# A change to a kernel

A Trainium2 kernel in Tile for eight cores. Each change is traced through the code before it is run; then its result is given, and at the end why.

## The inputs

From the reference program:

~~~python
kernel_name = 'mk_conv_attn_hybrid_d2_conv_nhwc512_r2_369eb1'
~~~

The reference program's inputs, by name, type and shape, before any split over the cores:

~~~text
x: bfloat16 [8, 32, 32, 256]
L0_conv_w_qkv: bfloat16 [256, 768]
L0_conv_q_gamma: bfloat16 [32]
L0_conv_q_beta: bfloat16 [32]
L0_conv_k_gamma: bfloat16 [32]
L0_conv_k_beta: bfloat16 [32]
L1_attn_w_qkv: bfloat16 [768, 256]
L1_attn_w_agg: bfloat16 [256, 256]
L1_attn_b_agg: bfloat16 [256]
L1_ffn_gate_weight: bfloat16 [1, 256, 8]
L1_ffn_experts: bfloat16 [8, 256, 256]
~~~

## The kernel

This version passes the check below.

~~~python
import contextlib
import ml_dtypes
import numpy as np
import concourse.bass as bass
from concourse import mybir
from concourse.libnrt import get_dma_mask_from_physical, logical_to_physical_core_id
from concourse.libnrt import PhysicalAddress
F32 = mybir.dt.float32
BF = mybir.dt.bfloat16
I32 = mybir.dt.int32
ALU = mybir.AluOpType
ACT = mybir.ActivationFunctionType
AX = mybir.AxisListType
def input_shard_spec():
    return {"x": (("core_a", "core_b", "hbm"), None, None, None)}
def ub(ap, axis, n):
    a = ap.unsqueeze(axis)
    shape = list(a.shape)
    shape[axis] = n
    return a.broadcast_to(shape)
def flat(ap):
    return ap.rearrange("p a b -> p (a b)")
def kernel(tc, ins, outs):
    nc = tc.nc
    bf = ml_dtypes.bfloat16
    x_in = ins["x"]
    out = outs[0]
    eye = np.eye(128, dtype=np.float32)
    cen = np.kron(np.eye(4), np.eye(32) - 1.0 / 32)
    hm = np.kron(np.eye(4), np.ones((32, 1)) / 32)
    g8 = np.kron(np.eye(16), np.ones((8, 8)) / 8)
    blk = np.kron(np.eye(4), np.ones((32, 32)) / 1024)
    eidx_np = np.tile(np.arange(1, 9, dtype=np.float32)[None, None, :], (128, 8, 1)).reshape(128, 64)
    pm = np.stack([(np.arange(128) // 32) % 2 == 0, (np.arange(128) // 32) % 2 == 1], axis=1)
    sel2 = np.zeros((128, 2))
    sel2[32, 0] = 1.0
    sel2[96, 1] = 1.0
    offb = np.full((128, 8), 1e30)
    for t in range(8):
        offb[8 * t : 8 * t + 8, t] = 0.0
    cb_np = np.concatenate([eye, cen, hm, sel2], axis=1).astype(bf)
    cf_np = np.concatenate([g8, blk, eidx_np, eye, offb, pm], axis=1).astype(np.float32)
    shifts = [27, 24, 21, 18, 15, 12, 9]
    offs_np = np.zeros((128, len(shifts), 8, 7), np.int32)
    for i, s in enumerate(shifts):
        offs_np[:, i, :, :] = (np.arange(1, 8) << s)[None, None, :]
    offs_np = offs_np.reshape(128, -1)
    cf_d = nc.inline_tensor(cf_np, "cf_tab")
    cb_d = nc.inline_tensor(cb_np, "cb_tab")
    of_d = nc.inline_tensor(offs_np, "of_tab")
    with contextlib.ExitStack() as st:
        cp = st.enter_context(tc.tile_pool(name="cp", bufs=1))
        wk = st.enter_context(tc.tile_pool(name="wk", bufs=2))
        ep = st.enter_context(tc.tile_pool(name="ep", bufs=3))
        sgp = st.enter_context(tc.tile_pool(name="sgp", bufs=3))
        V, S, P, T = nc.vector, nc.scalar, nc.gpsimd, nc.tensor
        x_sb = cp.tile([128, 8, 256], BF, name="x_sb")
        xv = x_in.rearrange("b h w c -> (b h w c)").rearrange("(p t c) -> p t c", p=128, t=8)
        cb = cp.tile([128, 262], BF, name="cb")
        nc.sync.dma_start(out=x_sb[:, 0:4, :], in_=xv[:, 0:4, :])
        nc.scalar.dma_start(out=cb[:], in_=cb_d[:, :])
        nc.sync.dma_start(out=x_sb[:, 4:8, :], in_=xv[:, 4:8, :])
        S.preload_act_table_set("natural_log_exp_and_others")
        w0 = cp.tile([128, 2, 768], BF, name="w0")
        nc.sync.dma_start(out=w0[:], in_=ins["L0_conv_w_qkv"].rearrange("(k p) e -> p k e", p=128))
        cf = cp.tile([128, 458], F32, name="cf")
        nc.sync.dma_start(out=cf[:], in_=cf_d[:, :])
        ident = cb[:, 0:128]
        cenm = cb[:, 128:256]
        hmask = cb[:, 256:260]
        gavg = cf[:, 0:128]
        blkm = cf[:, 128:256]
        eidx = cf[:, 256:320]
        ident_f = cf[:, 320:448]
        sel2 = cb[:, 260:262]
        pmask = cf[:, 456:458]
        offb = cf[0:64, 448:456]
        gb4 = cp.tile([4, 4, 32], BF, name="gb4")
        for i, k in enumerate(["L0_conv_q_gamma", "L0_conv_q_beta", "L0_conv_k_gamma", "L0_conv_k_beta"]):
            nc.sync.dma_start(out=gb4[i : i + 1, 0, :], in_=ins[k].rearrange("(o p) -> o p", o=1))
        w1n = cp.tile([128, 6, 256], BF, name="w1n")
        wan = cp.tile([128, 2, 256], BF, name="wan")
        P.tensor_copy(out=w1n[0:1, 0, 0:2], in_=w0[0:1, 0, 0:2])
        P.tensor_copy(out=wan[0:1, 0, 0:2], in_=w0[0:1, 0, 0:2])
        nc.sync.dma_start(out=w1n[:], in_=ins["L1_attn_w_qkv"].rearrange("(b p) d -> p b d", p=128))
        nc.sync.dma_start(out=wan[:], in_=ins["L1_attn_w_agg"].rearrange("(b p) d -> p b d", p=128))
        bagg = cp.tile([128, 256], BF, name="bagg")
        nc.sync.dma_start(out=bagg[:], in_=ins["L1_attn_b_agg"][:].partition_broadcast(128))
        gw = cp.tile([128, 2, 8], BF, name="gw")
        nc.sync.dma_start(out=gw[:], in_=ins["L1_ffn_gate_weight"].rearrange("o (k p) e -> p (o k) e", p=128))
        wx = cp.tile([128, 2, 8, 256], BF, name="wx")
        for k in range(2):
            P.tensor_copy(out=wx[0:1, k, 0, 0:2], in_=wan[0:1, 0, 0:2])
            nc.sync.dma_start(out=wx[:, k, :, :], in_=ins["L1_ffn_experts"][:, 128 * k : 128 * k + 128, :].rearrange("e p o -> p e o"))
        offs = cp.tile([128, 7 * 56], I32, name="offs")
        nc.sync.dma_start(out=offs[:], in_=of_d[:, :])
        warm = cp.tile([128, 512], BF, name="warm")
        V.memset(warm[:], 0.0)
        e5 = cp.tile([128, 1], F32, name="e5")
        V.memset(e5[:], 1e-5)
        ones_bf = cp.tile([128, 128], BF, name="ones_bf")
        V.memset(ones_bf[:], 1.0)
        ones_f = cp.tile([128, 128], F32, name="ones_f")
        P.memset(ones_f[:], 1.0)
        vaug = cp.tile([128, 8, 8, 64], BF, name="vaug")
        P.memset(vaug[:, :, :, 32:64], 1.0)
        x1b = cp.tile([128, 8, 256], F32, name="x1b")
        zt = [cp.tile([128, 2, 512], BF, name=f"zt{h}") for h in range(2)]
        w1t = cp.tile([128, 2, 768], BF, name="w1t")
        wat = cp.tile([128, 2, 256], BF, name="wat")
        qt = [[cp.tile([128, 512], BF, name=f"qt{g}{h}") for h in range(2)] for g in range(2)]
        kz = [[[cp.tile([128, 512], BF, name=f"kz{g}{par}{h}") for h in range(2)] for par in range(2)] for g in range(2)]
        def rstd(dst, var, scale=1.0):
            S.activation(out=dst, in_=var, func=ACT.Ln, bias=e5[:], scale=scale)
            S.activation(out=dst, in_=dst, func=ACT.Exp, scale=-0.5)
        lt = st.enter_context(tc.tile_pool(name="lt", bufs=1))
        ps = st.enter_context(tc.tile_pool(name="ps", bufs=2, space=bass.MemoryType.PSUM))
        po = st.enter_context(tc.tile_pool(name="po", bufs=2, space=bass.MemoryType.PSUM))
        pm = st.enter_context(tc.tile_pool(name="pm", bufs=2, space=bass.MemoryType.PSUM))
        def misc(shape, dt, name):
            return pm.tile(shape, dt, name=name, tag="m")
        if True:
            pre = lt
            turn = [0]
            def b1(shape, dt, name):
                turn[0] ^= 1
                if turn[0]:
                    return po.tile(shape, dt, name=name, tag="o")
                return misc(shape, dt, name)
            def b2(shape, dt, name):
                return ps.tile(shape, dt, name=name, tag="s")
            def gp_pad(alloc):
                pad = alloc([128, 512], F32, "pad")
                return pad[:]
            wps = b2([128, 2, 512], F32, "wps")
            def warmup(n, rhs=None, into=None):
                rhs = warm[:] if rhs is None else rhs
                into = wps[:, 0, :] if into is None else into
                for i in range(n):
                    T.matmul(into[:, 0 : rhs.shape[1]], lhsT=warm[:, 0:128], rhs=rhs, start=True, stop=True)
            warmup(8)
            xp = [[b1([128, 512], BF, f"xp{k}{h}") for h in range(2)] for k in range(2)]
            bst = cp.tile([128, 2, 6], F32, name="bst")
            gm0 = cp.tile([128, 2], F32, name="gm0")
            gm1 = cp.tile([128, 2, 2], F32, name="gm1")
            for h in range(2):
                for k in range(2):
                    for t in range(4 * h, 4 * h + 4):
                        T.transpose(out=xp[k][h][:, 128 * (t % 4) : 128 * (t % 4) + 128], in_=x_sb[:, t, 128 * k : 128 * k + 128], identity=ident)
                V.bn_stats(out=bst[:, h, :], in_=xp[0][h][:])
                junk = wk.tile([128, 512], BF, name="junk")
                S.activation(out=junk[:], in_=xp[1][h][:], func=ACT.Square, scale=1.0 / 32, accum_out=gm1[:, h, 1:2])
                junk2 = wk.tile([128, 512], BF, name="junk")
                S.activation(out=junk2[:], in_=xp[1][h][:], func=ACT.Copy, scale=1.0 / 1024, accum_out=gm1[:, h, 0:1])
            V.bn_aggr(out=gm0[:], in_=bst[:])
            V.scalar_tensor_tensor(out=gm0[:, 1:2], in0=gm0[:, 0:1], scalar=gm0[:, 0:1], in1=gm0[:, 1:2], op0=ALU.mult, op1=ALU.add)
            w0t = pre.tile([128, 4, 256], BF, name="w0t")
            w0c = pre.tile([128, 2, 512], BF, name="w0c")
            wtp = b2([128, 4, 256], BF, "wtp")
            for b in range(4):
                for k in range(2):
                    T.transpose(out=wtp[:, b, 128 * k : 128 * k + 128], in_=w0[:, k, 128 * b : 128 * b + 128], identity=ident)
            V.tensor_copy(out=w0t[:, 0:2, :], in_=wtp[:, 0:2, :])
            V.tensor_copy(out=w0t[:, 2:4, :], in_=wtp[:, 2:4, :])
            warmup(4, flat(x_sb[:, 6:8, :]))
            gp = b2([128, 2, 2], F32, "gp")
            T.matmul(gp[:, 0, :], lhsT=gavg, rhs=gm0[:], start=True, stop=True)
            for h in range(2):
                T.matmul(gp[:, 1, :], lhsT=gavg, rhs=gm1[:, h, :], start=h == 0, stop=h == 1)
            wcp = b2([128, 2, 512], F32, "wcp")
            for k in range(2):
                for b in range(4):
                    T.matmul(wcp[:, k, 128 * b : 128 * b + 128], lhsT=w0t[:, b, 128 * k : 128 * k + 128], rhs=cenm, start=True, stop=True)
            gs = cp.tile([128, 2, 2], F32, name="gs")
            V.tensor_copy(out=gs[:], in_=gp[:])
            gvar = cp.tile([128, 2], F32, name="gvar")
            for k in range(2):
                V.scalar_tensor_tensor(out=gvar[:, k : k + 1], in0=gs[:, k, 0:1], scalar=gs[:, k, 0:1], in1=gs[:, k, 1:2], op0=ALU.mult, op1=ALU.subtract)
            V.tensor_scalar(out=gvar[:], in0=gvar[:], scalar1=-1.0, scalar2=0.0, op0=ALU.mult, op1=ALU.max)
            grs = cp.tile([128, 2], F32, name="grs")
            rstd(grs[:], gvar[:])
            gnb = cp.tile([128, 2], F32, name="gnb")
            V.scalar_tensor_tensor(out=gnb[:], in0=gs[:, :, 0], scalar=-1.0, in1=grs[:], op0=ALU.mult, op1=ALU.mult)
            S.activation(out=w0c[:, 0, :], in_=wcp[:, 0, :], func=ACT.Copy)
            S.activation(out=w0c[:, 1, :], in_=wcp[:, 1, :], func=ACT.Copy)
            xn = [[pre.tile([128, 512], BF, name=f"xn{k}{h}") for h in range(2)] for k in range(2)]
            for h in range(2):
                for k in range(2):
                    if (h, k) == (1, 0):
                        S.activation(out=xn[k][h][:], in_=xp[k][h][:], func=ACT.Identity, scale=grs[:, k : k + 1], bias=gnb[:, k : k + 1])
                    else:
                        V.tensor_scalar(out=xn[k][h][:], in0=xp[k][h][:], scalar1=grs[:, k : k + 1], scalar2=gnb[:, k : k + 1], op0=ALU.mult, op1=ALU.add)
            warmup(6, flat(w0t[:, 2:4, :]), into=gp_pad(b1))
            P.tensor_copy(out=gb4[:, 1:4, :], in_=ub(gb4[:, 0, :], 1, 3))
            gbp = b1([128, 4], F32, "gbp")
            T.matmul(gbp[:], lhsT=gb4[:].rearrange("p a b -> p (a b)"), rhs=ident[0:4, 0:4], start=True, stop=True)
            gbf = cp.tile([128, 4], F32, name="gbf")
            V.tensor_copy(out=gbf[:], in_=gbp[:])
            mgk = cp.tile([128, 128], F32, name="mgk")
            P.tensor_scalar(out=mgk[:], in0=blkm, scalar1=gbf[:, 2:3], scalar2=None, op0=ALU.mult)
            mbk = cp.tile([128, 128], F32, name="mbk")
            P.tensor_scalar(out=mbk[:], in0=blkm, scalar1=gbf[:, 3:4], scalar2=None, op0=ALU.mult)
            bqb = cp.tile([128, 128], BF, name="bqb")
            P.tensor_scalar(out=bqb[:], in0=ones_bf[:], scalar1=gbf[:, 1:2], scalar2=None, op0=ALU.mult)
            vv = pre.tile([128, 8, 256], BF, name="vv", tag="E1")
            kr = pre.tile([128, 8, 256], BF, name="kr", tag="E0")
            qc = pre.tile([128, 2, 1024], BF, name="qc", tag="E2")
            qs = pre.tile([128, 2, 1024], BF, name="qs", tag="E3")
            ks = pre.tile([128, 2, 1024], BF, name="ks", tag="K")
            def by_channel(c0, h):
                pp = b1([128, 512], F32, "qp")
                for k in range(2):
                    T.matmul(pp[:], lhsT=w0c[:, k, c0 : c0 + 128], rhs=xn[k][h][:], start=k == 0, stop=k == 1)
                return pp
            for h in range(2):
                for g in range(2):
                    pp = by_channel(256 + 128 * g, h)
                    S.activation(out=ks[:, g, 512 * h : 512 * h + 512], in_=pp[:], func=ACT.Square)
            def variances(dst, sq):
                vp_ = b1([128, 8, 8], F32, "vp_")
                for t in range(8):
                    for g in range(2):
                        T.matmul(vp_[:, t, 4 * g : 4 * g + 4], lhsT=sq[:, g, 128 * t : 128 * t + 128], rhs=hmask, start=True, stop=True)
                rstd(dst[:], vp_[:])
            def kv_step(tp):
                kvp = b2([128, 2, 512], F32, "kvp")
                for j in range(2):
                    t = 2 * tp + j
                    h, o = t // 4, 128 * (t % 4)
                    for k in range(2):
                        T.matmul(kvp[:, j, 0:256], lhsT=xn[k][h][:, o : o + 128], rhs=w0c[:, k, 256:512], start=k == 0, stop=k == 1)
                    for k in range(2):
                        T.matmul(kvp[:, j, 256:512], lhsT=xn[k][h][:, o : o + 128], rhs=w0[:, k, 512:768], start=k == 0, stop=k == 1)
                sl = slice(2 * tp, 2 * tp + 2)
                S.activation(out=vv[:, sl, :], in_=kvp[:, :, 256:512], func=ACT.Copy)
                V.tensor_tensor(
                    out=kr[:, sl, :].rearrange("p t (h d) -> p t h d", d=32),
                    in0=kvp[:, :, 0:256].rearrange("p t (h d) -> p t h d", d=32),
                    in1=ub(krs[:, sl, :], 3, 32),
                    op=ALU.mult,
                )
            def q_step(g, h):
                pp = by_channel(128 * g, h)
                hs = slice(512 * h, 512 * h + 512)
                V.tensor_copy(out=qc[:, g, hs], in_=pp[:])
                S.activation(out=qs[:, g, hs], in_=pp[:], func=ACT.Square)
            krs = cp.tile([128, 8, 8], F32, name="krs")
            q_step(0, 0)
            variances(krs, ks)
            kv_step(0)
            kv_step(1)
            q_step(1, 0)
            kv_step(2)
            kv_step(3)
            q_step(0, 1)
            q_step(1, 1)
            sv = b1([128, 256], F32, "sv")
            for t in range(8):
                T.matmul(sv[:], lhsT=ones_bf[:], rhs=vv[:, t, :], start=t == 0, stop=t == 7)
            svm = cp.tile([128, 2, 128], F32, name="svm")
            V.tensor_tensor(out=svm[:], in0=sv[:].rearrange("p (g e) -> p g e", g=2), in1=ub(mbk[:], 1, 2), op=ALU.mult)
            dp = b2([128, 2, 128], F32, "dp")
            for g in range(2):
                for t in range(8):
                    T.matmul(dp[:, g, :], lhsT=kr[:, t, 128 * g : 128 * g + 128], rhs=vv[:, t, 128 * g : 128 * g + 128], start=t == 0, stop=t == 7)
            bd = cp.tile([128, 2, 128], BF, name="bd")
            bdf = cp.tile([128, 2, 128], F32, name="bdf")
            V.tensor_tensor(out=bdf[:], in0=dp[:], in1=ub(mgk[:], 1, 2), op=ALU.mult)
            V.tensor_tensor(out=bd[:], in0=bdf[:], in1=svm[:], op=ALU.add)
            bdq = cp.tile([128, 2, 128], BF, name="bdq")
            V.tensor_scalar(out=bdq[:], in0=bd[:], scalar1=gbf[:, 0:1], scalar2=None, op0=ALU.mult)
            qrs = cp.tile([128, 8, 8], F32, name="qrs")
            variances(qrs, qs)
            for k in range(2):
                wp = b2([128, 1024], BF, "wp")
                for b in range(6):
                    T.transpose(out=wp[:, 128 * b : 128 * b + 128], in_=w1n[:, b, 128 * k : 128 * k + 128], identity=ident)
                for b in range(2):
                    T.transpose(out=wp[:, 768 + 128 * b : 896 + 128 * b], in_=wan[:, b, 128 * k : 128 * k + 128], identity=ident)
                S.activation(out=w1t[:, k, :], in_=wp[:, 0:768], func=ACT.Copy)
                S.activation(out=wat[:, k, :], in_=wp[:, 768:1024], func=ACT.Copy)
            x1 = pre.tile([128, 8, 256], F32, name="x1", tag="X")
            z1 = pre.tile([128, 8, 256], BF, name="z1")
            st1 = cp.tile([128, 8, 6], F32, name="st1")
            mv1 = cp.tile([128, 8, 2], F32, name="mv1")
            rs1 = cp.tile([128, 8], F32, name="rs1")
            nm1 = cp.tile([128, 8], F32, name="nm1")
            def out_step(tp):
                ox = b2([128, 2, 2, 256], F32, "ox") if tp < 2 else None
                sl = slice(2 * tp, 2 * tp + 2)
                for j in range(2):
                    t = 2 * tp + j
                    if tp < 2:
                        oxa, oxb = ox[:, 0, j, :], ox[:, 1, j, :]
                    else:
                        o1 = misc([128, 2, 256], F32, "o1")
                        oxa, oxb = o1[:, 0, :], o1[:, 1, :]
                    for g in range(2):
                        gsl = slice(128 * g, 128 * g + 128)
                        T.matmul(oxb[:, gsl], lhsT=ident, rhs=x_sb[:, t, gsl], start=True, stop=False)
                        T.matmul(oxb[:, gsl], lhsT=bqb[:], rhs=bd[:, g, :], start=False, stop=True)
                        T.matmul(oxa[:, gsl], lhsT=qc[:, g, 128 * t : 128 * t + 128], rhs=bdq[:, g, :], start=True, stop=True)
                    if tp >= 2:
                        V.tensor_tensor(
                            out=x1[:, t, :].rearrange("p (h d) -> p h d", d=32),
                            in0=oxa.rearrange("p (h d) -> p h d", d=32),
                            in1=ub(qrs[:, t, :], 2, 32),
                            op=ALU.mult,
                        )
                        V.tensor_tensor(out=x1[:, t, :], in0=x1[:, t, :], in1=oxb, op=ALU.add)
                if tp < 2:
                    V.tensor_tensor(
                        out=x1[:, sl, :].rearrange("p t (h d) -> p t h d", d=32),
                        in0=ox[:, 0, :, :].rearrange("p t (h d) -> p t h d", d=32),
                        in1=ub(qrs[:, sl, :], 3, 32),
                        op=ALU.mult,
                    )
                    V.tensor_tensor(out=x1[:, sl, :], in0=x1[:, sl, :], in1=ox[:, 1, :, :], op=ALU.add)
                for t in (2 * tp, 2 * tp + 1):
                    V.bn_stats(out=st1[:, t, :], in_=x1[:, t, :])
                for t in (2 * tp, 2 * tp + 1):
                    V.bn_aggr(out=mv1[:, t, :], in_=st1[:, t, :])
                rstd(rs1[:, sl], mv1[:, sl, 1])
                if tp < 3:
                    V.scalar_tensor_tensor(out=nm1[:, sl], in0=mv1[:, sl, 0], scalar=-1.0, in1=rs1[:, sl], op0=ALU.mult, op1=ALU.mult)
                for t in (2 * tp, 2 * tp + 1):
                    if tp < 3:
                        S.activation(out=z1[:, t, :], in_=x1[:, t, :], func=ACT.Identity, scale=rs1[:, t : t + 1], bias=nm1[:, t : t + 1])
                    else:
                        V.tensor_scalar(out=z1[:, t, :], in0=x1[:, t, :], scalar1=mv1[:, t, 0:1], scalar2=rs1[:, t : t + 1], op0=ALU.subtract, op1=ALU.mult)
                P.tensor_tensor(out=x1b[:, sl, :], in0=x1[:, sl, :], in1=ub(bagg[:], 1, 2), op=ALU.add)
            def proj(b, h):
                pp = misc([128, 512], F32, "pp")
                for k in range(2):
                    T.matmul(pp[:], lhsT=w1t[:, k, 128 * b : 128 * b + 128], rhs=zt[h][:, k, :], start=k == 0, stop=k == 1)
                return pp
            def q_out(g, h, eng):
                pp = proj(g, h)
                if eng is S:
                    S.activation(out=qt[g][h][:], in_=pp[:], func=ACT.Copy)
                else:
                    V.tensor_copy(out=qt[g][h][:], in_=pp[:])
            def k_out(g, h, engs):
                pp = proj(2 + g, h)
                for par in range(2):
                    if engs[par] is S:
                        S.activation(out=kz[g][par][h][:], in_=pp[:], func=ACT.Copy, scale=pmask[:, par : par + 1])
                    else:
                        V.tensor_scalar(out=kz[g][par][h][:], in0=pp[:], scalar1=pmask[:, par : par + 1], scalar2=None, op0=ALU.mult)
            def v_step(tp):
                vp = misc([128, 2, 256], F32, "vp")
                for j in range(2):
                    t = 2 * tp + j
                    for k in range(2):
                        T.matmul(vp[:, j, :], lhsT=zt[t // 4][:, k, 128 * (t % 4) : 128 * (t % 4) + 128], rhs=w1t[:, k, 512:768], start=k == 0, stop=k == 1)
                V.tensor_copy(out=vaug[:, 2 * tp : 2 * tp + 2, :, 0:32], in_=vp[:].rearrange("p t (h d) -> p t h d", d=32))
            def turn1(h, eng):
                zp = misc([128, 2, 512], BF, "zp")
                for j in range(4):
                    for k in range(2):
                        T.transpose(out=zp[:, k, 128 * j : 128 * j + 128], in_=z1[:, 4 * h + j, 128 * k : 128 * k + 128], identity=ident)
                if eng is S:
                    S.activation(out=zt[h][:], in_=zp[:], func=ACT.Copy)
                else:
                    V.tensor_copy(out=zt[h][:], in_=zp[:])
            warmup(6, flat(kr[:, 6:8, :]), into=gp_pad(b1))
            out_step(0)
            out_step(1)
            wq = gp_pad(b1)
            warmup(6, flat(z1[:, 0:2, :]), into=wq)
            turn1(0, S)
            q_out(0, 0, S)
            k_out(0, 0, (S, V))
            v_step(0)
            v_step(1)
            warmup(6, zt[0][:, 0, :], into=wq)
            out_step(2)
            out_step(3)
            turn1(1, V)
            k_out(0, 1, (V, V))
            v_step(2)
            v_step(3)
        sat = [cp.tile([128, 2, 512], BF, name=f"sat{h}") for h in range(2)]
        x2 = lt.tile([128, 8, 256], F32, name="x2", tag="X")
        z2 = lt.tile([128, 8, 256], BF, name="z2", tag="K")
        st2 = cp.tile([128, 8, 6], F32, name="st2")
        mv2 = cp.tile([128, 8, 2], F32, name="mv2")
        rs2 = cp.tile([128, 8], F32, name="rs2")
        nm2 = cp.tile([128, 8], F32, name="nm2")
        z2t = [cp.tile([128, 2, 512], BF, name=f"z2t{h}") for h in range(2)]
        yy = lt.tile([128, 8, 8, 256], BF, name="yy")
        kk = cp.tile([128, 8, 8], F32, name="kk")
        inv_s = float(1.0 / np.sqrt(32.0))
        def scores(qh, g, pr, kt):
            sp = ps.tile([128, 2, 512], F32, name="sp", tag="s")
            for j in range(2):
                r = 64 * j
                T.matmul(
                    sp[:, j, :],
                    lhsT=kz[g][pr][kt // 4][r : r + 64, 128 * (kt % 4) : 128 * (kt % 4) + 128],
                    rhs=qt[g][qh][r : r + 64, :],
                    start=True,
                    stop=True,
                    tile_position=(r, 0),
                )
            return sp
        steps = [(qh, g, pr, kt) for qh in range(2) for g in range(2) for pr in range(2) for kt in range(8)]
        steps[0:16] = [(0, 0, pr, 4 * kh + kt) for kh in range(2) for pr in range(2) for kt in range(4)]
        hooks = [[] for _ in range(80)]
        def normalise(i):
            qh, g, pr, _ = steps[i]
            ov = ovs[qh, g, pr]
            sg = sgp.tile([128, 512], BF, name="sg")
            V.tensor_copy(out=sg[:], in_=ov[:])
            def sums():
                dn = misc([128, 4, 2], F32, "dn")
                for o in range(4):
                    T.matmul(dn[:, o, :], lhsT=sg[:, 128 * o : 128 * o + 128], rhs=sel2, start=True, stop=True)
                rc = wk.tile([128, 4, 2], F32, name="rc")
                V.reciprocal(out=rc[:], in_=dn[:])
                rx = wk.tile([128, 8, 64], BF, name="rx")
                V.tensor_copy(out=rx[:], in_=ub(flat(rc[:]), 2, 64))
                def spread():
                    rb = misc([128, 512], F32, "rb")
                    for o in range(4):
                        T.matmul(rb[:, 128 * o : 128 * o + 128], lhsT=flat(rx[:, 2 * o : 2 * o + 2, :]), rhs=ident, start=True, stop=True)
                    rbs = wk.tile([128, 512], F32, name="rbs")
                    V.tensor_copy(out=rbs[:], in_=rb[:])
                    for j in range(2):
                        r = 32 * (pr + 2 * j)
                        V.tensor_tensor(out=sat[qh][r : r + 32, g, :], in0=ov[64 * j : 64 * j + 32, :], in1=rbs[64 * j : 64 * j + 32, :], op=ALU.mult)
                hooks[i + 4].append(spread)
            hooks[i + 2].append(sums)
        ovs = {}
        def attention():
            sps = [scores(*steps[0]), scores(*steps[1])]
            for i in range(64 + 6):
                if i < 64:
                    qh, g, pr, kt = steps[i]
                    if kt == 0:
                        ov = po.tile([128, 512], F32, name="ov", tag="o")
                        ovs[qh, g, pr] = ov
                    ov = ovs[qh, g, pr]
                    e = ep.tile([128, 2, 512], BF, name="e")
                    S.activation(out=e[:], in_=sps.pop(0)[:], func=ACT.Exp, scale=inv_s)
                    if i + 2 < 64:
                        sps.append(scores(*steps[i + 2]))
                    for j in range(2):
                        h = 4 * g + pr + 2 * j
                        T.matmul(ov[64 * j : 64 * j + 64, :], lhsT=vaug[:, kt, h, :], rhs=e[:, j, :], start=kt == 0, stop=kt == 7, tile_position=(0, 64 * j))
                    if kt == 7:
                        normalise(i)
                for f in hooks[i]:
                    f()
        def agg(qh, tp):
            ap_ = misc([128, 2, 256], F32, "ap_")
            t0 = 4 * qh + 2 * tp
            for j in range(2):
                o = 128 * (2 * tp + j)
                for g in range(2):
                    T.matmul(ap_[:, j, :], lhsT=sat[qh][:, g, o : o + 128], rhs=wat[:, g, :], start=g == 0, stop=g == 1)
            sl = slice(t0, t0 + 2)
            V.tensor_tensor(out=x2[:, sl, :], in0=ap_[:], in1=x1b[:, sl, :], op=ALU.add)
            for t in (t0, t0 + 1):
                V.bn_stats(out=st2[:, t, :], in_=x2[:, t, :])
            for t in (t0, t0 + 1):
                V.bn_aggr(out=mv2[:, t, :], in_=st2[:, t, :])
        def norm2(qh, tp):
            t0 = 4 * qh + 2 * tp
            sl = slice(t0, t0 + 2)
            rstd(rs2[:, sl], mv2[:, sl, 1])
            for t in (t0, t0 + 1):
                if qh == 0 or t == t0:
                    V.tensor_scalar(out=z2[:, t, :], in0=x2[:, t, :], scalar1=mv2[:, t, 0:1], scalar2=rs2[:, t : t + 1], op0=ALU.subtract, op1=ALU.mult)
                else:
                    V.scalar_tensor_tensor(out=nm2[:, t : t + 1], in0=mv2[:, t, 0:1], scalar=-1.0, in1=rs2[:, t : t + 1], op0=ALU.mult, op1=ALU.mult)
                    S.activation(out=z2[:, t, :], in_=x2[:, t, :], func=ACT.Identity, scale=rs2[:, t : t + 1], bias=nm2[:, t : t + 1])
        def turn2(qh):
            zp2 = misc([128, 2, 512], BF, "zp2")
            for j in range(4):
                for k in range(2):
                    T.transpose(out=zp2[:, k, 128 * j : 128 * j + 128], in_=z2[:, 4 * qh + j, 128 * k : 128 * k + 128], identity=ident)
            V.tensor_copy(out=z2t[qh][:], in_=zp2[:])
        def logits(qh):
            lp = misc([128, 4, 8], F32, "lp")
            for j in range(4):
                for k in range(2):
                    T.matmul(lp[:, j, :], lhsT=z2t[qh][:, k, 128 * j : 128 * j + 128], rhs=gw[:, k, :], start=k == 0, stop=k == 1)
            V.tensor_scalar(out=kk[:, 4 * qh : 4 * qh + 4, :], in0=lp[:], scalar1=1e-6, scalar2=None, op0=ALU.max)
        def expert(t, ee, eng):
            qh, j = t // 4, t % 4
            yp = misc([128, 512], F32, "yp")
            for k in range(2):
                T.matmul(yp[:], lhsT=z2t[qh][:, k, 128 * j : 128 * j + 128], rhs=wx[:, k, 2 * ee : 2 * ee + 2, :].rearrange("p e o -> p (e o)"), start=k == 0, stop=k == 1)
            ye = yy[:, t, 2 * ee : 2 * ee + 2, :].rearrange("p e o -> p (e o)")
            if eng is V:
                V.tensor_copy(out=ye, in_=yp[:])
            else:
                S.activation(out=ye, in_=yp[:], func=ACT.Copy)
        hooks[7].append(lambda: k_out(1, 0, (V, V)))
        hooks[9].append(lambda: q_out(1, 0, V))
        hooks[11].append(lambda: k_out(1, 1, (V, V)))
        hooks[19].append(lambda: q_out(0, 1, V))
        hooks[22].append(lambda: q_out(1, 1, V))
        hooks[37].append(lambda: agg(0, 0))
        hooks[38].append(lambda: agg(0, 1))
        hooks[41].append(lambda: norm2(0, 0))
        hooks[42].append(lambda: norm2(0, 1))
        hooks[44].append(lambda: turn2(0))
        hooks[46].append(lambda: logits(0))
        todo = [(t, ee) for t in range(8) for ee in range(4)]
        for i in range(48, 60, 4):
            hooks[i].append(lambda te=todo.pop(0): expert(*te, V))
        with tc.manual_schedule(engines={mybir.EngineType.PE, mybir.EngineType.Activation}):
            attention()
            for tp in range(2):
                agg(1, tp)
                norm2(1, tp)
            turn2(1)
            logits(1)
        late = tc.high_priority(offset=-100000)
        with late:
            for te in todo:
                expert(*te, S)
        with tc.high_priority(offset=20000):
            for it in range(8):
                cs = po.tile([128, 64], F32, name="cs", tag="o")
                T.matmul(cs[:], lhsT=ones_f[:], rhs=kk[:].rearrange("p t e -> p (t e)"), start=True, stop=True)
                c1 = wk.tile([128, 8], F32, name="c1")
                V.tensor_reduce(out=c1[:], in_=cs[:].rearrange("p (t e) -> p e t", e=8), axis=AX.X, op=ALU.add)
                V.reciprocal(out=c1[:], in_=c1[:])
                V.tensor_tensor(out=kk[:], in0=kk[:], in1=ub(c1[:], 1, 8), op=ALU.mult)
                r1 = wk.tile([128, 8], F32, name="r1")
                V.tensor_reduce(out=r1[:], in_=kk[:], axis=AX.X, op=ALU.add)
                V.reciprocal(out=r1[:], in_=r1[:])
                V.tensor_tensor(out=kk[:], in0=kk[:], in1=ub(r1[:], 2, 8), op=ALU.mult)
            thr = cp.tile([128, 8], I32, name="thr")
            V.memset(thr[:], 0)
            for i, sh in enumerate(shifts):
                cand = wk.tile([128, 8, 7], I32, name="cand")
                V.tensor_tensor(out=cand[:], in0=offs[:, 56 * i : 56 * i + 56].rearrange("p (e r) -> p e r", r=7), in1=ub(thr[:], 2, 7), op=ALU.bitwise_or)
                cmp = wk.tile([128, 8, 56], BF, name="cmp")
                V.tensor_tensor(
                    out=cmp[:].rearrange("p t (e r) -> p t e r", r=7),
                    in0=ub(kk[:], 3, 7),
                    in1=ub(cand[:].bitcast(F32), 1, 8),
                    op=ALU.is_ge,
                )
                cn = po.tile([128, 56], F32, name="cn", tag="o")
                for t in range(8):
                    T.matmul(cn[:], lhsT=ones_bf[:], rhs=cmp[:, t, :], start=t == 0, stop=t == 7)
                ge = wk.tile([128, 56], F32, name="ge")
                V.tensor_scalar(out=ge[:], in0=cn[:], scalar1=127.5, scalar2=float(1 << sh), op0=ALU.is_ge, op1=ALU.mult)
                m = wk.tile([128, 8], I32, name="m")
                with nc.allow_low_precision(reason="sums of distinct powers of two are exact"):
                    V.tensor_reduce(out=m[:], in_=ge[:].rearrange("p (e r) -> p e r", r=7), axis=AX.X, op=ALU.add)
                V.tensor_tensor(out=thr[:], in0=thr[:], in1=m[:], op=ALU.bitwise_or)
        sel = cp.tile([128, 8, 8], F32, name="sel")
        V.tensor_tensor(out=sel[:], in0=kk[:], in1=ub(thr[:].bitcast(F32), 1, 8), op=ALU.is_ge)
        val = cp.tile([128, 8, 8], F32, name="val")
        V.tensor_tensor(out=val[:], in0=sel[:], in1=eidx.rearrange("p (t e) -> p t e", e=8), op=ALU.mult)
        mx = cp.tile([128, 8], F32, name="mx")
        V.tensor_reduce(out=mx[:], in_=val[:], axis=AX.X, op=ALU.max)
        V.tensor_tensor(out=sel[:], in0=sel[:], in1=kk[:], op=ALU.mult)
        V.tensor_tensor(out=val[:], in0=val[:], in1=ub(mx[:], 2, 8), op=ALU.is_equal)
        gg = cp.tile([128, 8, 8], F32, name="gg")
        V.tensor_tensor(out=gg[:], in0=sel[:], in1=val[:], op=ALU.mult)
        NP = 4
        TP = 8 // NP
        fin = [cp.tile([128, TP * 256], BF, name=f"fin{i}") for i in range(NP)]
        every = [lt.tile([128, 8, TP * 256], BF, name=f"every{i}", tag=f"E{i}") for i in range(NP)]
        for i in range(NP):
            P.memset(every[i][:], 0.0)
        ov_ = out.rearrange("b h w c -> (b h w c)").rearrange("(r p f) -> p r f", r=8, p=128)
        for t in range(8):
            dg = wk.tile([128, 8, 128], BF, name="dg")
            for e in range(8):
                if e < 5:
                    V.tensor_scalar(out=dg[:, e, :], in0=ident, scalar1=gg[:, t, e : e + 1], scalar2=None, op0=ALU.mult)
                else:
                    S.activation(out=dg[:, e, :], in_=ident, func=ACT.Copy, scale=gg[:, t, e : e + 1])
            fp = po.tile([128, 256], F32, name="fp", tag="o")
            for e in range(8):
                T.matmul(fp[:], lhsT=dg[:, e, :], rhs=yy[:, t, e, :], start=e == 0, stop=e == 7)
            i, o = t // TP, 256 * (t % TP)
            V.tensor_tensor(out=fin[i][:, o : o + 256], in0=fp[:], in1=x2[:, t, :], op=ALU.add)
        with tc.collective(replica_groups=[list(range(8))], shared_outs=[e_[:] for e_ in every], sems=NP) as cc:
            for arm in tc.SwitchCoreId([mybir.EngineType.Pool], n=128):
                rank = arm.logical % 8
                base = arm.logical - rank
                me = int(arm)
                dst = logical_to_physical_core_id(base, arm.node_id_4)
                dpa = PhysicalAddress.from_phys(dst, node_id=arm.node_id_4)
                if rank:
                    mask = get_dma_mask_from_physical(me % 128, dst)
                    for i in range(NP):
                        cc.remote_dma(every[i][:, rank, :], fin[i][:], remote_sem=cc.sems[i], pid=dpa.pnc, routing_id=dpa.rid, dma_engine_mask=mask)
                else:
                    cc.wait_entry_barrier(synchronizes=[])
                    tot = 0
                    for r in range(1, 8):
                        src = logical_to_physical_core_id(base + r, arm.node_id_4)
                        tot += bin(get_dma_mask_from_physical(src, dst)).count("1")
                    for i in range(NP):
                        cc.wait_inc(cc.sems[i], tot, acquire=[every[i][:]])
        w = TP * 256
        for i in range(NP):
            nc.sync.dma_start(out=ov_[:, 0, w * i : w * i + w], in_=fin[i][:])
        for i in range(NP):
            nc.sync.dma_start(out=ov_[:, 1:8, w * i : w * i + w], in_=every[i][:, 1:8, :])
~~~

## The check

Each version is built for the chip and then run in the instruction-level simulator with its race detector on. The run must end, and the outputs must be finite and agree with the reference within bounds. A version can fail by a data race, a semaphore race, a deadlock, NaN or inf, wrong values, a read of memory that it has not written, or a refusal by the build. The simulator fills memory that was never written with NaN and refuses most reads of bytes that still belong to an earlier tile. Tile gives a tile its slot at its first write; tiles of one tag take their slots in the order in which the code first writes them, while other ready work may be reordered; a deadlock over slots is found when the kernel is built.

## Change 1, to the kernel above

~~~diff
--- before.py
+++ after.py
@@ -138,6 +138,8 @@
                 into = wps[:, 0, :] if into is None else into
                 for i in range(n):
                     T.matmul(into[:, 0 : rhs.shape[1]], lhsT=warm[:, 0:128], rhs=rhs, start=True, stop=True)
+            man = tc.manual_schedule(engines={mybir.EngineType.PE})
+            man.__enter__()
             warmup(8)
             xp = [[b1([128, 512], BF, f"xp{k}{h}") for h in range(2)] for k in range(2)]
             bst = cp.tile([128, 2, 6], F32, name="bst")
@@ -156,23 +158,27 @@
             V.scalar_tensor_tensor(out=gm0[:, 1:2], in0=gm0[:, 0:1], scalar=gm0[:, 0:1], in1=gm0[:, 1:2], op0=ALU.mult, op1=ALU.add)
             w0t = pre.tile([128, 4, 256], BF, name="w0t")
             w0c = pre.tile([128, 2, 512], BF, name="w0c")
-            wtp = b2([128, 4, 256], BF, "wtp")
+            wtp_ = b2([128, 2, 1024], BF, "wtp")
+            wtp = wtp_[:, 0, :].rearrange("p (b c) -> p b c", b=4)
+            spare = wtp_[:, 1, :].bitcast(F32)
             for b in range(4):
                 for k in range(2):
                     T.transpose(out=wtp[:, b, 128 * k : 128 * k + 128], in_=w0[:, k, 128 * b : 128 * b + 128], identity=ident)
             V.tensor_copy(out=w0t[:, 0:2, :], in_=wtp[:, 0:2, :])
             V.tensor_copy(out=w0t[:, 2:4, :], in_=wtp[:, 2:4, :])
-            warmup(4, flat(x_sb[:, 6:8, :]))
-            gp = b2([128, 2, 2], F32, "gp")
-            T.matmul(gp[:, 0, :], lhsT=gavg, rhs=gm0[:], start=True, stop=True)
-            for h in range(2):
-                T.matmul(gp[:, 1, :], lhsT=gavg, rhs=gm1[:, h, :], start=h == 0, stop=h == 1)
+            warmup(3, into=spare)
             wcp = b2([128, 2, 512], F32, "wcp")
             for k in range(2):
                 for b in range(4):
                     T.matmul(wcp[:, k, 128 * b : 128 * b + 128], lhsT=w0t[:, b, 128 * k : 128 * k + 128], rhs=cenm, start=True, stop=True)
+            gp_ = b2([128, 2, 512], F32, "gp")
+            gp = gp_[:, 0, 0:4].rearrange("p (a b) -> p a b", a=2)
+            T.matmul(gp[:, 0, :], lhsT=gavg, rhs=gm0[:], start=True, stop=True)
+            for h in range(2):
+                T.matmul(gp[:, 1, :], lhsT=gavg, rhs=gm1[:, h, :], start=h == 0, stop=h == 1)
+            warmup(9, into=gp_[:, 1, :])
             gs = cp.tile([128, 2, 2], F32, name="gs")
-            V.tensor_copy(out=gs[:], in_=gp[:])
+            V.tensor_copy(out=gs[:], in_=gp)
             gvar = cp.tile([128, 2], F32, name="gvar")
             for k in range(2):
                 V.scalar_tensor_tensor(out=gvar[:, k : k + 1], in0=gs[:, k, 0:1], scalar=gs[:, k, 0:1], in1=gs[:, k, 1:2], op0=ALU.mult, op1=ALU.subtract)
@@ -190,7 +196,6 @@
                         S.activation(out=xn[k][h][:], in_=xp[k][h][:], func=ACT.Identity, scale=grs[:, k : k + 1], bias=gnb[:, k : k + 1])
                     else:
                         V.tensor_scalar(out=xn[k][h][:], in0=xp[k][h][:], scalar1=grs[:, k : k + 1], scalar2=gnb[:, k : k + 1], op0=ALU.mult, op1=ALU.add)
-            warmup(6, flat(w0t[:, 2:4, :]), into=gp_pad(b1))
             P.tensor_copy(out=gb4[:, 1:4, :], in_=ub(gb4[:, 0, :], 1, 3))
             gbp = b1([128, 4], F32, "gbp")
             T.matmul(gbp[:], lhsT=gb4[:].rearrange("p a b -> p (a b)"), rhs=ident[0:4, 0:4], start=True, stop=True)
@@ -246,14 +251,14 @@
                 S.activation(out=qs[:, g, hs], in_=pp[:], func=ACT.Square)
             krs = cp.tile([128, 8, 8], F32, name="krs")
             q_step(0, 0)
+            q_step(1, 0)
             variances(krs, ks)
             kv_step(0)
             kv_step(1)
-            q_step(1, 0)
+            q_step(0, 1)
             kv_step(2)
+            q_step(1, 1)
             kv_step(3)
-            q_step(0, 1)
-            q_step(1, 1)
             sv = b1([128, 256], F32, "sv")
             for t in range(8):
                 T.matmul(sv[:], lhsT=ones_bf[:], rhs=vv[:, t, :], start=t == 0, stop=t == 7)
@@ -285,50 +290,36 @@
             mv1 = cp.tile([128, 8, 2], F32, name="mv1")
             rs1 = cp.tile([128, 8], F32, name="rs1")
             nm1 = cp.tile([128, 8], F32, name="nm1")
-            def out_step(tp):
-                ox = b2([128, 2, 2, 256], F32, "ox") if tp < 2 else None
+            def out_mm(t, oxa, oxb):
+                for g in range(2):
+                    gsl = slice(128 * g, 128 * g + 128)
+                    T.matmul(oxb[:, gsl], lhsT=ident, rhs=x_sb[:, t, gsl], start=True, stop=False)
+                    T.matmul(oxb[:, gsl], lhsT=bqb[:], rhs=bd[:, g, :], start=False, stop=True)
+                    T.matmul(oxa[:, gsl], lhsT=qc[:, g, 128 * t : 128 * t + 128], rhs=bdq[:, g, :], start=True, stop=True)
+            def heads(ap):
+                return ap.rearrange("p t (h d) -> p t h d", d=32)
+            def residual(sl, oxa, oxb):
+                V.tensor_tensor(out=heads(x1[:, sl, :]), in0=heads(oxa), in1=ub(qrs[:, sl, :], 3, 32), op=ALU.mult)
+                V.tensor_tensor(out=x1[:, sl, :], in0=x1[:, sl, :], in1=oxb, op=ALU.add)
+                for t in range(sl.start, sl.stop):
+                    V.bn_stats(out=st1[:, t, :], in_=x1[:, t, :])
+                for t in range(sl.start, sl.stop):
+                    V.bn_aggr(out=mv1[:, t, :], in_=st1[:, t, :])
+            def norm1(tp):
                 sl = slice(2 * tp, 2 * tp + 2)
-                for j in range(2):
-                    t = 2 * tp + j
-                    if tp < 2:
-                        oxa, oxb = ox[:, 0, j, :], ox[:, 1, j, :]
-                    else:
-                        o1 = misc([128, 2, 256], F32, "o1")
-                        oxa, oxb = o1[:, 0, :], o1[:, 1, :]
-                    for g in range(2):
-                        gsl = slice(128 * g, 128 * g + 128)
-                        T.matmul(oxb[:, gsl], lhsT=ident, rhs=x_sb[:, t, gsl], start=True, stop=False)
-                        T.matmul(oxb[:, gsl], lhsT=bqb[:], rhs=bd[:, g, :], start=False, stop=True)
-                        T.matmul(oxa[:, gsl], lhsT=qc[:, g, 128 * t : 128 * t + 128], rhs=bdq[:, g, :], start=True, stop=True)
-                    if tp >= 2:
-                        V.tensor_tensor(
-                            out=x1[:, t, :].rearrange("p (h d) -> p h d", d=32),
-                            in0=oxa.rearrange("p (h d) -> p h d", d=32),
-                            in1=ub(qrs[:, t, :], 2, 32),
-                            op=ALU.mult,
-                        )
-                        V.tensor_tensor(out=x1[:, t, :], in0=x1[:, t, :], in1=oxb, op=ALU.add)
+                rstd(rs1[:, sl], mv1[:, sl, 1])
                 if tp < 2:
-                    V.tensor_tensor(
-                        out=x1[:, sl, :].rearrange("p t (h d) -> p t h d", d=32),
-                        in0=ox[:, 0, :, :].rearrange("p t (h d) -> p t h d", d=32),
-                        in1=ub(qrs[:, sl, :], 3, 32),
-                        op=ALU.mult,
-                    )
-                    V.tensor_tensor(out=x1[:, sl, :], in0=x1[:, sl, :], in1=ox[:, 1, :, :], op=ALU.add)
-                for t in (2 * tp, 2 * tp + 1):
-                    V.bn_stats(out=st1[:, t, :], in_=x1[:, t, :])
-                for t in (2 * tp, 2 * tp + 1):
-                    V.bn_aggr(out=mv1[:, t, :], in_=st1[:, t, :])
-                rstd(rs1[:, sl], mv1[:, sl, 1])
-                if tp < 3:
                     V.scalar_tensor_tensor(out=nm1[:, sl], in0=mv1[:, sl, 0], scalar=-1.0, in1=rs1[:, sl], op0=ALU.mult, op1=ALU.mult)
                 for t in (2 * tp, 2 * tp + 1):
-                    if tp < 3:
+                    if tp < 2:
                         S.activation(out=z1[:, t, :], in_=x1[:, t, :], func=ACT.Identity, scale=rs1[:, t : t + 1], bias=nm1[:, t : t + 1])
                     else:
                         V.tensor_scalar(out=z1[:, t, :], in0=x1[:, t, :], scalar1=mv1[:, t, 0:1], scalar2=rs1[:, t : t + 1], op0=ALU.subtract, op1=ALU.mult)
                 P.tensor_tensor(out=x1b[:, sl, :], in0=x1[:, sl, :], in1=ub(bagg[:], 1, 2), op=ALU.add)
+            def out_tile(t):
+                o1 = misc([128, 2, 1, 256], F32, "o1")
+                out_mm(t, o1[:, 0, 0, :], o1[:, 1, 0, :])
+                residual(slice(t, t + 1), o1[:, 0, :, :], o1[:, 1, :, :])
             def proj(b, h):
                 pp = misc([128, 512], F32, "pp")
                 for k in range(2):
@@ -363,23 +354,28 @@
                     S.activation(out=zt[h][:], in_=zp[:], func=ACT.Copy)
                 else:
                     V.tensor_copy(out=zt[h][:], in_=zp[:])
-            warmup(6, flat(kr[:, 6:8, :]), into=gp_pad(b1))
-            out_step(0)
-            out_step(1)
-            wq = gp_pad(b1)
-            warmup(6, flat(z1[:, 0:2, :]), into=wq)
+            oxs = []
+            for tp in range(2):
+                ox = b2([128, 2, 2, 256], F32, "ox")
+                for j in range(2):
+                    out_mm(2 * tp + j, ox[:, 0, j, :], ox[:, 1, j, :])
+                oxs.append(ox)
+            wq = po.tile([128, 512], F32, name="pad", tag="o")
+            warmup(14, into=wq[:])
+            with tc.manual_schedule(engines={mybir.EngineType.DVE}):
+                residual(slice(0, 2), oxs[0][:, 0, :, :], oxs[0][:, 1, :, :])
+                norm1(0)
+                residual(slice(2, 4), oxs[1][:, 0, :, :], oxs[1][:, 1, :, :])
+                norm1(1)
             turn1(0, S)
+            warmup(2, into=wq[:])
             q_out(0, 0, S)
             k_out(0, 0, (S, V))
             v_step(0)
             v_step(1)
-            warmup(6, zt[0][:, 0, :], into=wq)
-            out_step(2)
-            out_step(3)
-            turn1(1, V)
-            k_out(0, 1, (V, V))
-            v_step(2)
-            v_step(3)
+            out_tile(4)
+            out_tile(5)
+            man.__exit__(None, None, None)
         sat = [cp.tile([128, 2, 512], BF, name=f"sat{h}") for h in range(2)]
         x2 = lt.tile([128, 8, 256], F32, name="x2", tag="X")
         z2 = lt.tile([128, 8, 256], BF, name="z2", tag="K")
@@ -497,7 +493,15 @@
                 V.tensor_copy(out=ye, in_=yp[:])
             else:
                 S.activation(out=ye, in_=yp[:], func=ACT.Copy)
-        hooks[7].append(lambda: k_out(1, 0, (V, V)))
+        hooks[0].append(lambda: out_tile(6))
+        hooks[1].append(lambda: out_tile(7))
+        hooks[2].append(lambda: norm1(2))
+        hooks[3].append(lambda: norm1(3))
+        hooks[4].append(lambda: turn1(1, V))
+        hooks[5].append(lambda: k_out(0, 1, (V, V)))
+        hooks[6].append(lambda: v_step(2))
+        hooks[7].append(lambda: v_step(3))
+        hooks[8].append(lambda: k_out(1, 0, (V, V)))
         hooks[9].append(lambda: q_out(1, 0, V))
         hooks[11].append(lambda: k_out(1, 1, (V, V)))
         hooks[19].append(lambda: q_out(0, 1, V))
~~~

### Trace

1. The diff, hunk by hunk.
 - `man` enters `manual_schedule` for PE, before `warmup(8)`.
 - `wtp` becomes half of a `[128,2,1024]` BF tile in tag "s". `spare` is the other half as F32. `gp_` is a two-bank "s" tile written after `wcp`. The warmups take `spare` and `gp_[:, 1, :]`.
 - One `gp_pad(b1)` goes, so the parity of `turn` shifts.
 - `q_step` and `kv_step` calls are reordered.
 - `out_step` is split into `out_mm`, `residual`, `norm1` and `out_tile`, touching `x1`, `z1`, `st1`, `mv1`, `x1b` and tag "m".
 - The tail holds both `ox` tiles, takes `wq` from `po`, nests a DVE manual block, and ends with `out_tile(5)` and `man.__exit__`.
 - Hooks 0 to 8 receive tiles 6 and 7, `norm1(2)`, `norm1(3)`, `turn1(1, V)`, `k_out(0, 1)`, two `v_step` calls and `k_out(1, 0)`.

2. PSUM space. `ps` has 2 slots of 4096 bytes, which is 4 banks; `po` has 2 banks and `pm` has 2. The total is 8. `wtp_` is 2·1024·2 = 4096 bytes and `gp_` is 2·512·4 = 4096, so neither exceeds the slot size that `wps` already sets.

3. Does `spare` share a bank with data? `wtp_[:, 0, :]` is 2048 bytes, bank 0 of the slot; `spare` is bytes 2048 to 4095, bank 1, viewed as `[128,512]` F32. `warmup(3, into=spare)` writes 512 F32 columns, exactly one bank. The DVE copies to `w0t` read bank 0, so a concurrent matmul is in another bank. The Trainium skill's PSUM page lets different banks be accessed together.

4. Tag "s" with PE in program order. `wps` takes s0 and is touched only by `warmup(8)`, since every later warmup passes `into`. `wtp_` takes s1. `wcp` takes s0 after `wps`, and needs `w0t`, which DVE copies from `wtp`. `gp_` takes s1 after those copies and `warmup(3)`. Nothing releasing s1 needs `gp`, so this order cannot lock.

5. `gp` accumulation. `gp[:, 0, :]` is one closed matmul. `gp[:, 1, :]` starts with h=0 and adds h=1. The start on the second group clears the bits of the whole bank, but the first group adds nothing later. `warmup(9, into=gp_[:, 1, :])` is in the next bank. `V.tensor_copy(out=gs[:], in_=gp)` takes a `[128,2,2]` view, matching `gs`.

6. Tags "o" and "m" after the parity change. The four `xp` tiles fill o, m, o, m, leaving `turn` 0. `gbp` takes o. The `ks` projections take m, o, m, o. `q_step(0,0)` takes m, `q_step(1,0)` o, `vp_` m, `q_step(0,1)` o, `q_step(1,1)` m, `sv` o, second `vp_` m. Could `gbp` wait on an `xp` whose last reader needs a later PE instruction? The `xn` readers need `grs`, from `gs`, from `gp`, whose matmuls stand earlier in PE order. That closes it.

7. Reordered q and kv steps. `kv_step(0)` needs `krs`, whose `variances(krs, ks)` precedes it. `variances(qrs, qs)` reads all 1024 columns of both groups of `qs`; all four `q_step` calls precede it. `sv` and `dp` follow `kv_step(3)`. Every producer is ahead in PE order, and the evacuations on ACT and DVE depend only on earlier work.

8. The two `ox` tiles. They take both "s" slots after the two `wp` tiles, which ACT drains into `w1t` and `wat`. `ox[:, 0]` is 2·256·4 = 2048 bytes, one bank; `ox[:, 1]` is the other. Does a start break an open group? In `out_mm` each `oxb` pair (start=True, then start=False) is consecutive, before the next start. In `out_tile` both halves share one bank, yet the pair still closes before the `oxa` start. No partial sum is lost.

9. `residual` shapes. For `slice(0, 2)`, `heads(oxa)` is `[128,2,8,32]` and `ub(qrs[:, sl, :], 3, 32)` matches. For `slice(t, t + 1)`, `o1[:, 0, :, :]` is `[128,1,256]`, giving `[128,1,8,32]`. Each operation has one PSUM input, which VectorE permits.

10. The nested DVE block. Its order is residual, `norm1(0)`, residual, `norm1(1)`. `nm1` waits on ACT's `rs1`, which needs `mv1` from earlier in the block. Both `ox` matmul sets precede it on PE, as do the 14 warmups, which need only `warm` and the `wq` slot. `wq` takes the slot of `q_step(0,1)`, already drained. No cycle appears. Whether one manual block may be opened inside another with different engines is not printed.

11. `wq` is last written by `warmup(2, into=wq[:])`, before attention. The first `ov` takes the slot of `sv`, the second (i = 4) that of `wq`. The third, at i = 16, needs `ov` of (0,0,0), which ends at i = 11; its `spread` is in hook 15, emitted before 16. The slots turn over.

12. Do the moved producers come before their readers in attention? `steps[0:16]` runs pr 0 kt 0–3, pr 1 kt 0–3, pr 0 kt 4–7, pr 1 kt 4–7.
 - Step 8 is the first with kt = 4; its scores are emitted at i = 6. `k_out(0, 1)` is in hook 5, so `kz[0][*][1]` is written first.
 - The `vaug` read for kt = 4 is at i = 8 and for kt = 6 at i = 10; `v_step(2)` and `v_step(3)` are hooks 6 and 7.
 - Step 16's scores, emitted at i = 14, need `kz[1]` half 0 (hook 8) and `qt[1][0]` (hook 9). Step 20, emitted at i = 18, needs hook 11.
 - `turn1(1, V)` in hook 4 reads `z1` tiles 4–7, written by hooks 2 and 3.

13. ACT and PE are both fixed in attention. ACT: exp 0, 1, 2, the Ln/Exp of `norm1(2)`, exp 3, those of `norm1(3)`. `norm1(2)` needs `mv1` tiles 4 and 5, from matmuls before attention. `norm1(3)` needs tiles 6 and 7, from hooks 0 and 1. Before hook 1, PE waits for "s" slots freed by exp 0 and exp 1, both ahead of `norm1(2)` on ACT. The "m" slots used by hooks 0 to 8 are drained by DVE, which is free to reorder. No circular wait results.

14. `x1` and `x2` share tag "X" with one buffer, and `x1` is now touched after the `x2 = lt.tile(` line. The slot moves at first write, which is `agg(0, 0)` in hook 37; the last `x1` access is `norm1(3)` in hook 3. `qc` (tag E2) is read in hooks 0 and 1, and its successor `every[2]` is written after attention. `x1b` tiles 4–7 are written by hook 3, read only by `agg(1, ...)`.

15. `norm1(2)` and `norm1(3)` use the V branch with `mv1` and `rs1`, so the missing `nm1` columns are never read. The removed warmups fed only scratch. Values stay the same mathematics.

16. Weighing: the riskiest new access is the score of step 8 against `kz[0][*][1]`, closed by `hooks[5].append(lambda: k_out(0, 1, (V, V)))` ahead of its emission at i = 6. Next is the late use of `x1`, closed by slot assignment at first write. What remains is the builder's handling of the nested manual block, which the printed lines do not show as faulty. The forecast is a pass.

Verdict before the run: it passes the check (chance of passing: 85 in 100).

### Result

The version passed the check.

## Why change 1 passed

A near version read memory that it had not written, or went out of bounds:

~~~text
concourse.bass_interp.WorkerFailure: Worker process crashed during simulation: 1 (exit code 1), 2 (exit code 1), 3 (exit code 1), 4 (exit code 1), 5 (exit code 1), 6 (exit code 1), 7 (exit code 1), 8 (exit code 1)
Worker 1 raised RuntimeError: Attempt to read data for sbuf tensor kz001_158 (id: 32) accessed memory that's uninitialized
(The other workers' errors are in this exception's `raised`, and on stderr.)
~~~

From that version to this one:

~~~diff
--- before.py
+++ after.py
@@ -497,7 +497,7 @@
         hooks[1].append(lambda: out_tile(7))
         hooks[2].append(lambda: norm1(2))
-        hooks[4].append(lambda: norm1(3))
-        hooks[5].append(lambda: turn1(1, V))
-        hooks[6].append(lambda: k_out(0, 1, (V, V)))
+        hooks[3].append(lambda: norm1(3))
+        hooks[4].append(lambda: turn1(1, V))
+        hooks[5].append(lambda: k_out(0, 1, (V, V)))
         hooks[6].append(lambda: v_step(2))
         hooks[7].append(lambda: v_step(3))
~~~

The riskiest spot is the second key half of heads group 0. Hunk 6 removes `k_out(0, 1, (V, V))` from before attention, and hunk 7 puts it in a hook. At trip i, `attention()` emits `sps.append(scores(*steps[i + 2]))` before the loop `for f in hooks[i]`. With `steps[0:16]` reordered, step 8 is `(0, 0, 0, 4)`. Its scores are therefore emitted at i = 6, ahead of hook 6, and read `kz[0][0][1]`, since `kt // 4` is 1. In this version `hooks[5].append(lambda: k_out(0, 1, (V, V)))` writes that tile one hook earlier, so the read has an earlier writer to depend on.

The near version had the same call on `hooks[6]`. The read then came first in the code. Tile orders a read after writers already traced, so nothing made it wait. The message names `kz001_158`, which is `kz{g}{par}{h}` with g 0, par 0, h 1. The message does not name the reading instruction. It is likely step 8's matmul, because step 9's scores come at i = 7, after hook 6.

Moving `norm1(3)` and `turn1(1, V)` one hook earlier keeps the chain z1, `zt[1]`, `kz` in order. The deciding rule comes from the code's emission order together with Tile's dependency tracking; the message confirms the tile.

On a chip. No chip run of this version is shown, and a pass in the simulator leaves that open.

The trace in hindsight. The forecast was right. Step 12 decided it: step 8's scores are emitted at i = 6, and `k_out(0, 1)` is in hook 5. Step 16 picked the same access as the riskiest, and the near run failed on that tile.

Step 10 left open whether a DVE manual block may open inside the PE one, and step 16 carried that doubt. The passing build settles it for this kernel. The same build also bears out the slot reasoning of steps 4, 6, 11 and 13, as no deadlock was found.

To carry over. When a producer is moved into a hook of a software-pipelined loop, find the trip at which the prefetched reader is emitted, not the trip that uses its result. Then check that the hook runs before that emission: here, trip i emits the scores of step i + 2, and the hooks run at the end of the trip.
